# A change to a kernel

A Trainium2 kernel in raw Bass. Each change is traced through the code before it is run; then its result is given, and at the end why.

## The inputs

From the reference program:

~~~python
kernel_name = 'mk_flamingo_gated_d1_seqx_r4_33f162'
~~~

The reference program's inputs, by name, type and shape:

~~~text
x: float32 [4, 512, 512]
ctx_1024: float32 [4, 512, 256]
g_xattn: float32 [1]
g_ffn: float32 [1]
L0_xattn_in_proj_w: float32 [512, 256]
L0_xattn_conv_w: float32 [512, 4]
L0_xattn_conv_b: float32 [512]
L0_xattn_x_proj_w: float32 [48, 512]
L0_xattn_dt_proj_w: float32 [512, 16]
L0_xattn_dt_proj_b: float32 [512]
L0_xattn_A_log: float32 [512, 16]
L0_xattn_D: float32 [512]
L0_ffn_w1: float32 [2048, 512]
L0_ffn_g1: float32 [512]
L0_ffn_w2: float32 [2048, 512]
L0_ffn_g2: float32 [512]
L0_ffn_w3: float32 [512, 2048]
L0_ffn_g3: float32 [2048]
~~~

## The kernel

This version passes the check below. Parts that the changes do not touch are left out, as marked.

~~~python
from contextlib import ExitStack
import numpy as np
import concourse.bass as bass
from concourse import mybir
F32 = mybir.dt.float32
BF16 = mybir.dt.bfloat16
F16 = mybir.dt.float16
F8 = mybir.dt.float8e4
ALU = mybir.AluOpType
ACT = mybir.ActivationFunctionType
AX = mybir.AxisListType
P = 128
B, L, D = 4, 512, 512
DM, NS, DR, DC = 256, 16, 16, 4
H = 2048
ET = D // P
Q = 4
NH = NS // 4
KQ = B * ET
LAG_A, LAG_B, LAG_C, LAG_D, LAG_E = 4, 5, 6, 7, 8
FIRST = KQ - LAG_C
NB = 5
XB = 3
WCH = 12
MAGIC = float(1.5 * 2**23)
OFFSET16 = 1536.0
QMAGIC = MAGIC + float(np.float16(OFFSET16).view(np.uint16))
ALPHA_AT = 15
TERN_AT = 9
ARTANH_HALF = 0.5493061443340549
LN_EPS, RMS_EPS = 1e-5, 1e-8
# ... lines 32 to 78 left out
ORDER = ring_order()
RING = {job: n for n, job in enumerate(ORDER)}
def abs_chunks(s):
    if s >= 8:
        return []
    k, q = divmod(s, Q)
    return {0: [6 * k], 1: [6 * k + 1], 2: [6 * k + 2, 6 * k + 3], 3: [6 * k + 4, 6 * k + 5]}[q]
def flamingo_block(nc, x, ctx_in, g_xattn, g_ffn, in_proj_w, conv_w, conv_b, x_proj_w, dt_proj_w, dt_proj_b,
                   A_log, D_skip, w1, g1, w2, g2, w3, g3, out):
    scratch = nc.dram_tensor("bc_scratch", [B, 2 * NS, L], F32).ap()
    with ExitStack() as ctx:
        def sb(name, shape, dt=F32):
            return ctx.enter_context(nc.sbuf_tensor(name, shape, dt))
        def psum(name, shape, dt=F32):
            return ctx.enter_context(nc.psum_tensor(name, shape, dt))
        def sem(name):
            return ctx.enter_context(nc.semaphore(name))
# ... lines 96 to 131 left out
        b_rep = sb("b_rep", [P, 2, NH, L])
        c_rep = sb("c_rep", [P, NH, L])
        dA = sb("dA", [P, 2, NH, L])
        hb = sb("hb", [P, 4, NH, L])
        yz = sb("yz", [P, L])
        work = sb("work", [P, L])
# ... lines 138 to 147 left out
        am = sb("am", [P, 2])
        aq = sb("aq", [P, 2])
        deq = sb("deq", [P, 2, 2])
        a12T = sb("a12T", [P, 2, ET, P], BF16)
        h = sb("h", [P, 2, H])
        h_ss = sb("h_ss", [P, 3])
        h_max = sb("h_max", [P, 2])
        h_sc = sb("h_sc", [P, 6])
        h_deq = sb("h_deq", [P, 1])
        hT = sb("hT", [P, H // P, P], BF16)
        ring = [psum(f"ring{j}", [P, 512]) for j in range(NB)]
        dl_ps = psum("dl_ps", [P, L])
        du_ps = psum("du_ps", [P, L])
        y_ps = psum("y_ps", [P, L])
        ld_ctx = sem("ld_ctx")
        ld_win = sem("ld_win")
        ld_small = sem("ld_small")
        ld_alog = sem("ld_alog")
        ld_gate = sem("ld_gate")
        ld_g = sem("ld_g")
        ld_xt = [sem(f"ld_xt{j}") for j in range(2)]
        ld_x1 = [sem(f"ld_x1_{j}") for j in range(XB)]
        ld_w = [sem(f"ld_w{j}") for j in range(2)]
        sc_out = sem("sc_out")
        ld_b = [sem(f"ld_b{j}") for j in range(2)]
        ld_c = sem("ld_c")
        st_out = [sem(f"st_out{j}") for j in range(XB)]
        full = [sem(f"ring_full{j}") for j in range(NB)]
        pool_seq = sem("pool_seq")
        dve_seq = sem("dve_seq")
        masks = sem("masks")
        ident16_done = sem("ident16_done")
        a_done = sem("a_done")
        gate_done = sem("gate_done")
        win_done = sem("win_done")
        ctxT_done = sem("ctxT_done")
        tap_done = sem("tap_done")
        conv_done = sem("conv_done")
        u_done = sem("u_done")
        xdbl_done = sem("xdbl_done")
        sp_relu = sem("sp_relu")
        sp_w = sem("sp_w")
        sp_log = sem("sp_log")
        sp_corr = sem("sp_corr")
        sp_log1p = sem("sp_log1p")
        delta_done = sem("delta_done")
        act_seq = sem("act_seq")
        du_done = sem("du_done")
        skip_done = sem("skip_done")
        dl_bc = sem("dl_bc")
        du_bc = sem("du_bc")
        exp_done = sem("exp_done")
        dbu_done = sem("dbu_done")
        scan_done = sem("scan_done")
        hc_done = sem("hc_done")
        sum_done = sem("sum_done")
        y_done = sem("y_done")
        yz_done = sem("yz_done")
        x1_done = sem("x1_done")
        zvar = sem("zvar")
        zrstd = sem("zrstd")
        zbias = sem("zbias")
        z_done = sem("z_done")
        fvar = sem("fvar")
        frstd = sem("frstd")
        fbias = sem("fbias")
        xn_done = sem("xn_done")
        a_mul = sem("a_mul")
        a_scale = sem("a_scale")
        a_quant = sem("a_quant")
        aT_done = sem("aT_done")
        silu_done = sem("silu_done")
        deq_done = sem("deq_done")
        h_done = sem("h_done")
        hss_done = sem("hss_done")
        h_mul = sem("h_mul")
        h_ms = sem("h_ms")
        h_rstd = sem("h_rstd")
        h_scale = sem("h_scale")
        h_quant = sem("h_quant")
        hT_dve = sem("hT_dve")
        hT_act = sem("hT_act")
        o_done = sem("o_done")
        w_abs = sem("w_abs")
        w_scale = sem("w_scale")
        w_tern = sem("w_tern")
        wT_done = sem("wT_done")
        w_tot = sem("w_tot")
        w_mean = sem("w_mean")
        at_ln = sem("at_ln")
        def bank(job):
            return ring[RING[job] % NB]
        def filled(eng, job):
            eng.wait_ge(full[RING[job] % NB], RING[job] // NB + 1)
        def freed_by(job):
            kind, i = job[0], job[1]
            c = job[2] if len(job) > 2 else 0
            return {
                "winT": (win_done, i + 1), "xprojT": (win_done, 3), "dtwT": (win_done, 4),
                "ctxT": (ctxT_done, 2 * i + c + 1), "inproj": (conv_done, ET * i + c + 1),
                "xproj": (xdbl_done, i + 1), "dt": (sp_relu, i + 1), "yzT": (x1_done, i + 1),
                "aT": (aT_done, i + 1), "gate": (silu_done, 4 * i + c + 1), "up": (h_done, 4 * i + c + 1),
                "hT": (hT_act if c else hT_dve, i + 1), "down": (o_done, i + 1),
                "wsum": (w_mean, 1), "wT": (wT_done, 4 * i + c + 1),
            }[kind]
        def bank16(job):
            return bank(job)[:, :].bitcast(F16)
        def low_half(words):
            return words.bitcast(F16).rearrange("p (d half) -> p d half", half=2)[:, :, 0]
        def chunk_src(c):
            m, r = divmod(c, 4)
            if m < 2:
                w = (w1, w2)[m]
                return w[512 * r:512 * (r + 1), :].rearrange("(t p) d -> p t d", p=P)
            return w3[P * r:P * (r + 1), :].rearrange("p (t d) -> p t d", d=512)
        def chunk_buf(j):
            return h[:, j % 2, :].rearrange("p (t d) -> p t d", t=4)
        def chunk_ld(j):
            return ld_w[j % 2], 16 * (j // 2 + 1)
        def wT_dst(c, i):
            m, r = divmod(c, 4)
            if m < 2:
                return (w1T, w2T)[m][:, i, 512 * r:512 * (r + 1)]
            return w3T[:, 4 * i:4 * i + 4, P * r:P * (r + 1)]
        def wT_src(c, i):
            part = bank(("wT", c, i))[:, :]
            return part if c < 8 else part.rearrange("p (a d) -> p a d", a=4)
        block = ctx.enter_context(nc.Block())
        @block.sync
        def _(sp):
            sp.dma_start(gates[:, 0:1], g_xattn.partition_broadcast(P)).then_inc(ld_gate, 16)
            sp.dma_start(gates[:, 1:2], g_ffn.partition_broadcast(P)).then_inc(ld_gate, 16)
            sp.dma_start(ctx_nat[:, :, :], ctx_in[0].rearrange("(t p) d -> p t d", p=P)).then_inc(ld_ctx, 16)
            win_nat = hb[:, 0, 0:2, :].rearrange("p a (t d) -> p (a t) d", d=DM)
            sp.dma_start(win_nat, in_proj_w.rearrange("(t p) d -> p t d", p=P)).then_inc(ld_win, 16)
            sp.dma_start(hb[0:DR + 2 * NS, 1, 0, :], x_proj_w).then_inc(ld_win, 16)
            sp.dma_start(hb[:, 2, 0, 0:ET * DR].rearrange("p (t r) -> p t r", r=DR),
                         dt_proj_w.rearrange("(t p) r -> p t r", p=P)).then_inc(ld_win, 16)
            sp.dma_start(conv_col[:, :, :], conv_w.rearrange("(t p) c -> p t c", p=P)).then_inc(ld_small, 16)
            with nc.allow_non_contiguous_dma(reason="channel vectors as columns"):
                for col, vec in ((convb_col, conv_b), (dtb_col, dt_proj_b), (d_col, D_skip)):
                    sp.dma_start(col[:, :], vec.rearrange("(t p) -> p t", p=P)).then_inc(ld_small, 16)
                for lo in range(4):
                    sp.dma_start(a_neg[32 * lo:32 * lo + 32, :, :],
                                 A_log.rearrange("(k e) n -> e k n", e=32)[:, :, NH * lo:NH * (lo + 1)])\
                      .then_inc(ld_alog, 16)
            def load_b(b):
                sp.wait_ge(xdbl_done, b + 1)
                sp.dma_start(scratch[b], xdbl[DR:DR + 2 * NS, :]).then_inc(sc_out, 16)
                sp.wait_ge(sc_out, 16 * (b + 1))
                if b >= 2:
                    sp.wait_ge(dbu_done, 16 * (b - 1))
                for lo in range(4):
                    sp.dma_start(b_rep[32 * lo:32 * lo + 32, b % 2, :, :],
                                 scratch[b, NH * lo:NH * (lo + 1), :].partition_broadcast(32))\
                      .then_inc(ld_b[b % 2], 16)
            def load_c(b):
                if b >= 1:
                    sp.wait_ge(hc_done, 16 * b)
                for lo in range(4):
                    sp.dma_start(c_rep[32 * lo:32 * lo + 32, :, :],
                                 scratch[b, NS + NH * lo:NS + NH * (lo + 1), :].partition_broadcast(32))\
                      .then_inc(ld_c, 16)
            def load_x1(b):
                if b >= XB:
                    sp.wait_ge(st_out[b % XB], 16 * ET * (b // XB))
                sp.dma_start(x1[:, b % XB, :, :], x[b].rearrange("(t p) d -> p t d", p=P)).then_inc(ld_x1[b % XB], 16)
            def load_xt(k):
                b, et = divmod(k, ET)
                if k >= 2:
                    sp.wait_ge(yz_done, k - 1)
                sp.dma_start(xt[:, k % 2, :], x[b, P * et:P * (et + 1), :]).then_inc(ld_xt[k % 2], 16)
            def load_chunk(j):
                if 2 <= j < WCH + 2:
                    sp.wait_ge(w_abs, j - 1)
                if j >= WCH + 2:
                    filled(sp, ("wT", j - WCH - 2, 3))
                sp.dma_start(chunk_buf(j), chunk_src(j % WCH)).then_inc(chunk_ld(j)[0], 16)
            def store_out(ft):
                b, t = divmod(ft, ET)
                sp.wait_ge(o_done, ft + 1)
                sp.dma_start(out[b, P * t:P * (t + 1), :], x1[:, b % XB, t, :]).then_inc(st_out[b % XB], 16)
            sp.wait_ge(ctxT_done, 2)
            sp.dma_start(ctx_nat[:, :, :], ctx_in[1].rearrange("(t p) d -> p t d", p=P)).then_inc(ld_ctx, 16)
            load_xt(0)
            load_b(0)
            load_c(0)
            load_x1(0)
            load_xt(1)
            load_chunk(0)
            load_chunk(1)
            for g, dst in ((g1, g1b), (g2, g2b), (g3, g3b)):
                sp.dma_start(dst[:, :], g.partition_broadcast(P)).then_inc(ld_g, 16)
            for k in range(KQ):
                b, et = divmod(k, ET)
                if et == 0 and b + 2 < B:
                    sp.wait_ge(ctxT_done, 2 * (b + 2))
                    sp.dma_start(ctx_nat[:, :, :], ctx_in[b + 2].rearrange("(t p) d -> p t d", p=P))\
                      .then_inc(ld_ctx, 16)
                for q in range(Q):
                    s = Q * k + q
                    if q == 1 and k >= LAG_E:
                        store_out(k - LAG_E)
                    if q == 2 and 1 <= k and k + 1 < KQ:
                        load_xt(k + 1)
                    for c in abs_chunks(s):
                        load_chunk(c + 2)
                    if TERN_AT < s < TERN_AT + WCH - 1:
                        load_chunk(s - TERN_AT + WCH + 1)
                    if et == ET - 1 and b + 1 < B:
                        if q == 1:
                            load_b(b + 1)
                        if q == 2:
                            load_x1(b + 1)
# ... lines 362 to 369 left out
        def _(pool):
            g = nc.gpsimd
            n = [0]
            def link(ins):
                n[0] += 1
                ins.then_inc(pool_seq, 1)
                pool.wait_ge(pool_seq, n[0])
            link(g.memset(ident[:, :], 0.0))
            g.affine_select(out=ident[:, :], in_=ident[:, :], compare_op=ALU.not_equal, fill=1.0, base=0,
# ... lines 379 to 386 left out
            for j in range(2):
                g.memset(dA[:, j, :, 0:1], 0.0).then_inc(masks, 1)
            link(g.memset(sel_s[:, :], 0.0))
            for lo in range(4):
                link(g.affine_select(out=sel_s[:, :], in_=sel_s[:, :], compare_op=ALU.not_equal, fill=1.0,
                                     base=-32 * lo, pattern=[[-1, 32]], channel_multiplier=1))
            g.memset(ones[:, :], 1.0).then_inc(masks, 1)
            g.memset(half_neg[:, :], -0.5).then_inc(masks, 1)
            g.memset(minus_magic[:, :], -MAGIC).then_inc(masks, 1)
            def mul_du(k):
                pool.wait_ge(sp_log1p, k + 1)
                g.tensor_tensor(delta[:, k % 2, :], delta[:, k % 2, :], skip[:, k % 2, :], ALU.add)\
                 .then_inc(delta_done, 1)
                pool.wait_ge(delta_done, k + 1)
                pool.wait_ge(u_done, ET * (k // ET + 1))
                if k >= 2:
                    pool.wait_ge(du_bc, Q * (k - 1))
                g.tensor_tensor(du[:, k % 2, :], delta[:, k % 2, :], u[:, k % ET, :], ALU.mult).then_inc(du_done, 1)
            def mul_gains(ft):
                pool.wait_ge(xn_done, ft + 1)
                if ft == 0:
                    pool.wait_ge(ld_g, 16 * 3)
                g.tensor_tensor(a12[:, 0, :], a12[:, 1, :], g1b[:, :], ALU.mult).then_inc(a_mul, 1)
                pool.wait_ge(a_mul, 2 * ft + 1)
                g.tensor_tensor(a12[:, 1, :], a12[:, 1, :], g2b[:, :], ALU.mult).then_inc(a_mul, 1)
            def gated_y(k):
                pool.wait_ge(y_done, k + 1)
                pool.wait_ge(z_done, k + 1)
                g.tensor_tensor(yz[:, :], yz[:, :], xt[:, k % 2, :], ALU.mult).then_inc(yz_done, 1)
            def h_gain(ft, i):
                half = slice(H // 2 * i, H // 2 * (i + 1))
                pool.wait_ge(hss_done, 2 * ft + i + 1)
                g.tensor_tensor(h[:, ft % 2, half], h[:, ft % 2, half], g3b[:, half], ALU.mult).then_inc(h_mul, 1)
            def hidden_rstd(ft):
                pool.wait_ge(h_ms, ft + 1)
                g.tensor_tensor(h_sc[:, 1:2], h_sc[:, 0:1], half_neg[:, :], ALU.pow).then_inc(h_rstd, 1)
            def row_rstd(ft):
                pool.wait_ge(fvar, ft + 1)
                g.tensor_tensor(fsc[:, 1:2], fsc[:, 0:1], half_neg[:, :], ALU.pow).then_inc(frstd, 1)
            for k in range(KQ):
                b, et = divmod(k, ET)
                fta, ftb, ftc = k - LAG_A, k - LAG_B, k - LAG_C
                for q in range(Q):
                    s = Q * k + q
                    if q == 1 and k >= 1:
                        gated_y(k - 1)
                    if q in (1, 2) and ftc >= 0:
                        h_gain(ftc, q - 1)
                    if q == 3:
                        if k + 1 < KQ:
                            mul_du(k + 1)
                        if fta >= 0:
                            row_rstd(fta)
                        if ftc >= 0:
                            hidden_rstd(ftc)
                    pool.wait_ge(scan_done, s + 1)
                    if s % 16 == 0:
                        pool.wait_ge(ld_c, 64 * (b + 1))
                    g.tensor_tensor(hb[:, s % 4, :, :], hb[:, s % 4, :, :], c_rep[:, :, :], ALU.mult)\
                     .then_inc(hc_done, 1)
                    if q == 0:
                        pool.wait_ge(zvar, k + 1)
                        g.tensor_tensor(zsc[:, 1:2], zsc[:, 0:1], half_neg[:, :], ALU.pow).then_inc(zrstd, 1)
                        if ftb >= 0:
                            mul_gains(ftb)
            mul_gains(FIRST + 1)
            gated_y(KQ - 1)
            h_gain(FIRST, 0)
            for ft in range(FIRST, KQ):
                h_gain(ft, 1)
                hidden_rstd(ft)
                if ft == FIRST:
                    row_rstd(ft + 2)
                if ft + 2 < KQ:
                    mul_gains(ft + 2)
                if ft + 3 < KQ:
                    row_rstd(ft + 3)
                if ft + 1 < KQ:
                    h_gain(ft + 1, 0)
        @block.scalar
        def _(act):
            a = nc.scalar
            n = [0]
            EXP_LN = "natural_log_exp_and_others"
            act.wait_ge(ld_gate, 32)
            a.activation(gates[:, :], gates[:, :], ACT.Tanh).then_inc(gate_done, 1)
            a.preload_act_table_set(EXP_LN)
            def copy_out(job, dst, src, done):
                filled(act, job)
                a.activation(dst, src, ACT.Copy).then_inc(done, 1)
            for i in range(2):
                copy_out(("winT", i), w_inT[:, i, :], bank(("winT", i))[:, :], win_done)
            copy_out(("xprojT", 0), w_xT[:, :, :],
                     bank(("xprojT", 0))[:, 0:ET * (DR + 2 * NS)].rearrange("p (t r) -> p t r", t=ET), win_done)
            copy_out(("dtwT", 0), w_dtT[:, :], bank(("dtwT", 0))[0:DR, :], win_done)
            def ctx_evac(b):
                for i in range(2):
                    copy_out(("ctxT", b, i), ctxT[:, i, :], bank(("ctxT", b, i))[:, :], ctxT_done)
            def tap(b, et):
                job, m = ("inproj", b, et), ET * b + et
                filled(act, job)
                if m == 0:
                    act.wait_ge(ld_small, 64)
                if b >= 1:
                    act.wait_ge(du_done, m - ET + 1)
                    act.wait_ge(skip_done, m - ET + 1)
                a.activation(u[:, et, :], bank(job)[:, :], ACT.Identity, bias=convb_col[:, et:et + 1],
                             scale=conv_col[:, et, DC - 1:DC]).then_inc(tap_done, 1)
            def silu_u(b, et):
                act.wait_ge(conv_done, ET * b + et + 1)
                a.activation(u[:, et, :], u[:, et, :], ACT.Silu).then_inc(u_done, 1)
            def xproj_evac(b):
                job = ("xproj", b)
                filled(act, job)
                if b >= 1:
                    act.wait_ge(sc_out, 16 * b)
                a.activation(xdbl[:, :], bank(job)[0:DR + 2 * NS, :], ACT.Copy).then_inc(xdbl_done, 1)
            def a_link(ins):
                n[0] += 1
                ins.then_inc(act_seq, 1)
                act.wait_ge(act_seq, n[0])
# ... lines 508 to 529 left out
            def skip_mul(k):
                et = k % ET
                act.wait_ge(delta_done, k + 1)
                a.activation(skip[:, k % 2, :], u[:, et, :], ACT.Copy, scale=d_col[:, et:et + 1]).then_inc(skip_done, 1)
            def exps(s):
                act.wait_ge(dl_bc, s + 1)
                if s == 0:
                    act.wait_ge(a_done, 2)
                    act.wait_ge(masks, 7)
                if s >= 2:
                    act.wait_ge(scan_done, s - 1)
                for i in range(NH):
                    ins = a.activation(dA[:, s % 2, i, 1:L], dl_ps[:, 1:L], ACT.Exp,
                                       scale=a_neg[:, s % 16, i:i + 1])
                ins.then_inc(exp_done, 1)
            def gate_silu(ft, c):
                job = ("gate", ft, c)
                filled(act, job)
                act.wait_ge(deq_done, ft + 1)
                a.activation(h[:, ft % 2, 512 * c:512 * c + 512], bank(job)[:, :], ACT.Silu,
                             scale=deq[:, ft % 2, 0:1]).then_inc(silu_done, 1)
            def normalise(ft):
                act.wait_ge(fbias, ft + 1)
                if ft >= 1:
                    filled(act, ("aT", ft - 1))
                a.activation(a12[:, 1, :], x1[:, (ft // ET) % XB, ft % ET, :], ACT.Identity,
                             bias=fsc[:, 2:3], scale=fsc[:, 1:2]).then_inc(xn_done, 1)
            def quant(ft):
                act.wait_ge(a_scale, ft + 1)
                for i in range(2):
                    a.activation(a12[:, i, :], a12[:, i, :], ACT.Copy, bias=QMAGIC,
                                 scale=aq[:, i:i + 1]).then_inc(a_quant, 1)
# ... lines 562 to 573 left out
            def quant_hidden(ft):
                act.wait_ge(h_scale, ft + 1)
                for i in range(2):
                    half = h[:, ft % 2, H // 2 * i:H // 2 * (i + 1)]
                    a.activation(half, half, ACT.Copy, bias=QMAGIC, scale=h_sc[:, 4:5]).then_inc(h_quant, 1)
            def evac_aT(ft):
                filled(act, ("aT", ft))
                a.activation(a12T[:, :, :, :].rearrange("p m a b -> p (m a b)"), bank16(("aT", ft)), ACT.Copy,
                             bias=-OFFSET16).then_inc(aT_done, 1)
            def square_sum(ft, i):
                act.wait_ge(h_done, 4 * ft + 2 * (i + 1))
                act.wait_ge(sp_log1p, min(ft + LAG_C + 1, KQ))
                if ft >= 1:
                    act.wait_ge(h_ms, ft)
                if 2 * ft + i > 0:
                    act.wait_ge(hss_done, 2 * ft + i)
                a.activation(squares, h[:, ft % 2, H // 2 * i:H // 2 * (i + 1)], ACT.Square,
                             accum_out=h_ss[:, i:i + 1]).then_inc(hss_done, 1)
            def evac_hT(ft):
                job = ("hT", ft, 1)
                filled(act, job)
                a.activation(hT[:, 8:16, :].rearrange("p a b -> p (a b)"), bank16(job), ACT.Copy, bias=-OFFSET16)\
                 .then_inc(hT_act, 1)
# ... lines 597 to 686 left out
        @block.vector
        def _(dve):
            v = nc.vector
            n = [0]
            def mark(ins):
                n[0] += 1
                ins.then_inc(dve_seq, 1)
                return n[0]
            def after(count):
                dve.wait_ge(dve_seq, count)
            def link(ins):
                after(mark(ins))
            def conv_tap(b, et, shift):
                job, m = ("inproj", b, et), ET * b + et
                dve.wait_ge(tap_done, m + 1)
                filled(dve, job)
                return v.scalar_tensor_tensor(u[:, et, shift:L], bank(job)[:, 0:L - shift],
                                              conv_col[:, et, DC - 1 - shift:DC - shift], u[:, et, shift:L],
                                              ALU.mult, ALU.add)
            dve.wait_ge(a_done, 1)
            v.tensor_scalar(a_neg[:, :, :], a_neg[:, :, :], -1.0, None, ALU.mult).then_inc(a_done, 1)
            for et in range(ET):
                for shift in (1, 2):
                    link(conv_tap(0, et, shift))
                conv_tap(0, et, 3).then_inc(conv_done, 1)
            def lost_digits(k):
                dve.wait_ge(sp_w, k + 1)
                v.scalar_tensor_tensor(delta[:, k % 2, :], du[:, k % 2, :], -1.0, delta[:, k % 2, :],
                                       ALU.add, ALU.subtract).then_inc(sp_corr, 1)
            def log1p(k):
                dve.wait_ge(sp_corr, k + 1)
                dve.wait_ge(sp_log, k + 1)
                v.tensor_tensor(delta[:, k % 2, :], work[:, :], delta[:, k % 2, :], ALU.subtract).then_inc(sp_log1p, 1)
            lost_digits(0)
            log1p(0)
            dve.wait_ge(sp_log1p, 1)
            v.tensor_tensor(delta[:, 0, :], delta[:, 0, :], skip[:, 0, :], ALU.add).then_inc(delta_done, 1)
            dve.wait_ge(delta_done, 1)
            dve.wait_ge(u_done, 1)
            v.tensor_tensor(du[:, 0, :], delta[:, 0, :], u[:, 0, :], ALU.mult).then_inc(du_done, 1)
            def add_input(s):
                b = s // 16
                dve.wait_ge(du_bc, s + 1)
                if s % 16 == 0:
                    dve.wait_ge(ld_b[b % 2], 64 * (b // 2 + 1))
                if s >= 4:
                    dve.wait_ge(sum_done, (s - 4) // 2 + 1)
                v.tensor_tensor(hb[:, s % 4, :, :], du_ps[:, :].unsqueeze(1).to_broadcast([P, NH, L]),
                                b_rep[:, b % 2, :, :], ALU.mult).then_inc(dbu_done, 1)
            def scan(s):
                dve.wait_ge(exp_done, s + 1)
                dve.wait_ge(dbu_done, s + 1)
                flat = hb[:, s % 4, :, :].rearrange("p a l -> p (a l)")
                v.tensor_tensor_scan(flat, dA[:, s % 2, :, :].rearrange("p a l -> p (a l)"), flat, 0.0,
                                     ALU.mult, ALU.add).then_inc(scan_done, 1)
            def evac_magic(job, dst, signal):
                filled(dve, job)
                v.tensor_scalar(dst, bank16(job), -OFFSET16, None, ALU.add).then_inc(signal, 1)
            def mul_up(ft, c):
                job = ("up", ft, c)
                filled(dve, job)
                dve.wait_ge(silu_done, 4 * ft + c + 1)
                dst = h[:, ft % 2, 512 * c:512 * c + 512]
                v.scalar_tensor_tensor(dst, bank(job)[:, :], deq[:, ft % 2, 1:2], dst, ALU.mult, ALU.mult).then_inc(h_done, 1)
            def add_scan(k):
                bb, e2 = divmod(k, ET)
                job = ("yzT", k)
                filled(dve, job)
                if k == 0:
                    dve.wait_ge(gate_done, 1)
                if e2 == 0:
                    dve.wait_ge(ld_x1[bb % XB], 16 * (bb // XB + 1))
                dst = x1[:, bb % XB, :, P * e2:P * (e2 + 1)]
                v.scalar_tensor_tensor(dst, bank(job)[:, :].rearrange("p (t e) -> p t e", e=P),
                                       gates[:, 0:1], dst, ALU.mult, ALU.add).then_inc(x1_done, 1)
            def row_stats(ft):
                if ft % ET == 0:
                    dve.wait_ge(x1_done, ET * (ft // ET + 1))
                return v.bn_stats(fst[:, :], x1[:, (ft // ET) % XB, ft % ET, :])
            def row_var():
                v.tensor_scalar(fsc[:, 0:1], fmv[:, 1:2], 1.0 + RMS_EPS, RMS_EPS * LN_EPS,
                                ALU.mult, ALU.add).then_inc(fvar, 1)
            def row_bias(ft):
                dve.wait_ge(frstd, ft + 1)
                v.tensor_scalar(fsc[:, 2:3], fmv[:, 0:1], fsc[:, 1:2], -1.0, ALU.mult, ALU.mult).then_inc(fbias, 1)
            def quant_scales(ft, between):
                dve.wait_ge(a_mul, 2 * ft + 2)
                red = mark(v.tensor_reduce(am[:, :], a12[:, :, :], AX.X, ALU.max, apply_absolute_value=True))
                between(0)
                after(red)
                clip = mark(v.tensor_scalar(am[:, :], am[:, :], 1e-4, 1.0 / 127.0, ALU.max, ALU.mult))
                between(1)
                after(clip)
                v.reciprocal(aq[:, :], am[:, :]).then_inc(a_scale, 1)
                if ft >= 2:
                    dve.wait_ge(silu_done, 4 * (ft - 1))
                    dve.wait_ge(h_done, 4 * (ft - 1))
                v.tensor_tensor(deq[:, ft % 2, :], am[:, :], alpha[:, 0:2], ALU.mult)\
                 .then_inc(deq_done, 1)
            def weight_scales():
                dve.wait_ge(w_abs, WCH)
                v.tensor_reduce(wtot[:, :], wsum[:, :].rearrange("p (m c) -> p m c", c=4), AX.X, ALU.add)\
                 .then_inc(w_tot, 1)
                filled(dve, ("wsum", 0))
                v.tensor_scalar(wm[:, :], bank(("wsum", 0))[:, 0:3], 1.0 / (H * D), None, ALU.mult).then_inc(w_mean, 1)
                dve.wait_ge(w_mean, 1)
                link(v.tensor_scalar(at[:, 0, :], wm[:, :], RMS_EPS, None, ALU.add))
                link(v.tensor_scalar(at[:, 1, :], at[:, 0, :], 2 * ARTANH_HALF, None, ALU.mult))
                v.reciprocal(w_inv[:, :], at[:, 1, :])
                link(v.tensor_scalar(at[:, 2, :], wm[:, :], -1.0, 1.0, ALU.mult, ALU.add))
                link(v.reciprocal(at[:, 3, :], at[:, 2, :]))
                v.scalar_tensor_tensor(at[:, 5, :], wm[:, :], 1.0, at[:, 3, :], ALU.add, ALU.mult).then_inc(w_scale, 1)
                link(v.tensor_tensor(at[:, 4, :], wm[:, :], wm[:, :], ALU.mult))
            def alpha_small():
                link(v.tensor_scalar(at[:, 1, :], at[:, 4, :], 1.0 / 17.0, None, ALU.mult))
                for odd in (15, 13, 11, 9, 7, 5, 3):
                    link(v.scalar_tensor_tensor(at[:, 1, :], at[:, 1, :], 1.0 / odd, at[:, 4, :], ALU.add, ALU.mult))
                link(v.scalar_tensor_tensor(alpha[:, :], at[:, 1, :], 1.0, wm[:, :], ALU.add, ALU.mult))
                link(v.tensor_scalar(at_mask[:, :], wm[:, :], 0.25, None, ALU.is_ge))
            def alpha_large():
                dve.wait_ge(at_ln, 1)
                link(v.tensor_scalar(at[:, 7, :], at[:, 6, :], 0.5, None, ALU.mult))
                link(v.copy_predicated(alpha[:, :], at_mask[:, :], at[:, 7, :]))
                dve.wait_ge(gate_done, 1)
                link(v.tensor_tensor(alpha[:, 2:3], alpha[:, 2:3], gates[:, 1:2], ALU.mult))
            def add_skip(k):
                dve.wait_ge(sum_done, 2 * (k + 1))
                dve.wait_ge(skip_done, k + 1)
                if k >= 1:
                    filled(dve, ("yzT", k - 1))
                v.tensor_tensor(yz[:, :], y_ps[:, :], skip[:, k % 2, :], ALU.add).then_inc(y_done, 1)
            def output(ft):
                b, t = divmod(ft, ET)
                job = ("down", ft)
                filled(dve, job)
                dst = x1[:, b % XB, t, :]
                v.scalar_tensor_tensor(dst, bank(job)[:, :], h_deq[:, :], dst, ALU.mult, ALU.add).then_inc(o_done, 1)
            def hidden_deq(ft):
                if ft >= 1:
                    dve.wait_ge(o_done, ft)
                link(v.tensor_scalar(h_deq[:, :], h_sc[:, 3:4], alpha[:, 2:3], 1.0 / 127.0, ALU.mult, ALU.mult))
            def square_total(ft):
                dve.wait_ge(hss_done, 2 * (ft + 1))
                return mark(v.tensor_tensor(h_ss[:, 2:3], h_ss[:, 0:1], h_ss[:, 1:2], ALU.add))
            def mean_square(ft):
                v.tensor_scalar(h_sc[:, 0:1], h_ss[:, 2:3], 1.0 / H, RMS_EPS, ALU.mult, ALU.add).then_inc(h_ms, 1)
            def hidden_max(ft, i):
                dve.wait_ge(h_mul, 2 * ft + i + 1)
                return mark(v.tensor_reduce(h_max[:, i:i + 1], h[:, ft % 2, H // 2 * i:H // 2 * (i + 1)], AX.X, ALU.max,
                                            apply_absolute_value=True))
            def hidden_scales(ft, between):
                after(hidden_max(ft, 1))
                link(v.tensor_tensor(h_sc[:, 2:3], h_max[:, 0:1], h_max[:, 1:2], ALU.max))
                dve.wait_ge(h_rstd, ft + 1)
                clip = mark(v.tensor_scalar(h_sc[:, 3:4], h_sc[:, 2:3], h_sc[:, 1:2], 1e-4, ALU.mult, ALU.max))
                between()
                after(clip)
                link(v.reciprocal(h_sc[:, 5:6], h_sc[:, 3:4]))
                v.tensor_scalar(h_sc[:, 4:5], h_sc[:, 5:6], h_sc[:, 1:2], 127.0, ALU.mult, ALU.mult)\
                 .then_inc(h_scale, 1)
            def evac_hT(ft):
                evac_magic(("hT", ft, 0), hT[:, 0:8, :].rearrange("p a b -> p (a b)"), hT_dve)
            def evac_aT(ft):
                evac_magic(("aT", ft), a12T[:, :, :, :].rearrange("p m a b -> p (m a b)"), aT_done)
            for k in range(KQ):
# ... lines 852 to 854 left out
                for q in range(Q):
# ... lines 856 to 859 left out
                    if q == 2 and ftc >= 0:
                        ss = square_total(ftc)
                        hidden_max(ftc, 0)
                    scan(s)
                    if q == 0 and fte >= 0:
                        output(fte)
                    if q == 0:
                        dve.wait_ge(ld_xt[k % 2], 16 * (k // 2 + 1))
                        st = mark(v.bn_stats(zst[:, :], xt[:, k % 2, :]))
                        if nxt:
                            taps = mark(conv_tap(b + 1, et, 1))
                        after(st)
                        st = mark(v.bn_aggr(zmv[:, :], zst[:, :]))
                        if nxt:
                            after(taps)
                            taps = mark(conv_tap(b + 1, et, 2))
                        after(st)
                        if k >= 1:
                            dve.wait_ge(z_done, k)
                        v.tensor_scalar(zsc[:, 0:1], zmv[:, 1:2], LN_EPS, None, ALU.add).then_inc(zvar, 1)
                        if nxt:
                            after(taps)
                            conv_tap(b + 1, et, 3).then_inc(conv_done, 1)
                        if ftd >= 0:
                            hidden_deq(ftd)
                    if q == 1:
                        if ftc >= 0:
                            mul_up(ftc, 2)
                            mul_up(ftc, 3)
                        dve.wait_ge(zrstd, k + 1)
                        v.tensor_scalar(zsc[:, 2:3], zmv[:, 0:1], zsc[:, 1:2], -1.0, ALU.mult, ALU.mult)\
                         .then_inc(zbias, 1)
                        if ftb >= 0:
                            quant_scales(ftb, lambda i: evac_hT(ftd) if ftd >= 0 and i == 0 else None)
                    if q == 2:
                        if ftc >= 0:
                            after(ss)
                            mean_square(ftc)
                        if k >= 1:
                            add_scan(k - 1)
                        if fta >= 0:
                            st = mark(row_stats(fta))
                        if k + 1 < KQ:
                            lost_digits(k + 1)
                        if fta >= 0:
                            after(st)
                            st = mark(v.bn_aggr(fmv[:, :], fst[:, :]))
                        if k + 1 < KQ:
                            log1p(k + 1)
                        if fta >= 0:
                            after(st)
                            row_var()
                    if q == 3:
                        if ftb >= 0:
                            mul_up(ftb, 0)
                        if ftc >= 0:
                            hidden_scales(ftc, lambda: row_bias(fta))
                        elif fta >= 0:
                            row_bias(fta)
                        if ftb >= 0:
                            mul_up(ftb, 1)
                    if TERN_AT <= s < TERN_AT + WCH:
                        c = s - TERN_AT
                        dve.wait_ge(*chunk_ld(WCH + c))
                        v.tensor_scalar(h[:, c % 2, :], h[:, c % 2, :], w_inv[:, c // 4:c // 4 + 1], MAGIC,
                                        ALU.mult, ALU.add).then_inc(w_tern, 1)
                    if s == TERN_AT - 1:
                        weight_scales()
                    if s == ALPHA_AT:
                        alpha_small()
                        alpha_large()
            output(FIRST - 2)
            add_skip(KQ - 1)
            quant_scales(FIRST + 1, lambda i: None)
            for ft in range(FIRST, KQ + 1):
                if ft < KQ:
                    mul_up(ft, 2)
                    mul_up(ft, 3)
                hidden_deq(ft - 1)
                evac_hT(ft - 1)
                if ft + 1 < KQ:
                    evac_aT(ft + 1)
                if ft < KQ:
                    ss = square_total(ft)
                    hidden_max(ft, 0)
                    after(ss)
                    mean_square(ft)
                if ft == FIRST:
                    add_scan(KQ - 1)
                    link(row_stats(ft + 2))
                    link(v.bn_aggr(fmv[:, :], fst[:, :]))
                    row_var()
                if ft + 1 < KQ:
                    mul_up(ft + 1, 0)
                    mul_up(ft + 1, 1)
                if ft == FIRST:
                    row_bias(ft + 2)
                if ft < KQ:
                    hidden_scales(ft, lambda: None)
                if ft + 3 < KQ:
                    link(row_stats(ft + 3))
                    link(v.bn_aggr(fmv[:, :], fst[:, :]))
                    row_var()
                if ft + 2 < KQ:
                    quant_scales(ft + 2, lambda i: None)
                if ft + 3 < KQ:
                    row_bias(ft + 3)
                output(ft - 1)
        @block.tensor
        def _(pe):
            mm, tr = nc.tensor.matmul, nc.tensor.transpose
            def take(job):
                n = RING[job]
                if n >= NB:
                    pe.wait_ge(*freed_by(ORDER[n - NB]))
                return bank(job), full[n % NB]
            def transpose4(job, src, rows=P, cols=P, step=P):
                dst, done = take(job)
                for t in range(4):
                    ins = tr(dst[0:cols, step * t:step * t + rows], src(t), ident[0:rows, 0:rows])
                ins.then_inc(done, 1)
            pe.wait_ge(masks, 1)
            pe.wait_ge(ld_win, 48)
            win_nat = hb[:, 0, 0:2, :].rearrange("p a (t d) -> p (a t) d", d=DM)
            for i in range(2):
                transpose4(("winT", i), lambda t: win_nat[:, t, P * i:P * (i + 1)])
            transpose4(("xprojT", 0), lambda t: hb[0:48, 1, 0, P * t:P * (t + 1)], rows=48, step=48)
            transpose4(("dtwT", 0), lambda t: hb[:, 2, 0, DR * t:DR * (t + 1)], cols=DR)
            def ctx_transpose(b):
                pe.wait_ge(ld_ctx, 16 * (b + 1))
                for i in range(2):
                    transpose4(("ctxT", b, i), lambda t: ctx_nat[:, t, P * i:P * (i + 1)])
            def in_proj(b, et):
                pe.wait_ge(ctxT_done, 2 * (b + 1))
                if b == 0:
                    pe.wait_ge(win_done, 2)
                dst, done = take(("inproj", b, et))
                for i in range(2):
                    ins = mm(dst[:, :], w_inT[:, i, P * et:P * (et + 1)], ctxT[:, i, :], start=(i == 0), stop=(i == 1))
                ins.then_inc(done, 1)
            def x_proj(b, ets):
                job = ("xproj", b)
                dst, done = take(job) if 0 in ets else (bank(job), full[RING[job] % NB])
                pe.wait_ge(win_done, 3)
                for et in ets:
                    pe.wait_ge(u_done, ET * b + et + 1)
                    ins = mm(dst[0:DR + 2 * NS, :], w_xT[:, et, :], u[:, et, :], start=(et == 0), stop=(et == ET - 1))
                if ET - 1 in ets:
                    ins.then_inc(done, 1)
            def dt_proj(k):
                et = k % ET
                dst, done = take(("dt", k))
                pe.wait_ge(win_done, 4)
                pe.wait_ge(xdbl_done, k // ET + 1)
                mm(dst[:, :], w_dtT[:, P * et:P * (et + 1)], xdbl[0:DR, :], start=True, stop=True).then_inc(done, 1)
            def bcast_delta(s):
                k, q = divmod(s, Q)
                pe.wait_ge(delta_done, k + 1)
                if s == 0:
                    pe.wait_ge(masks, 2)
                if s >= 1:
                    pe.wait_ge(exp_done, s)
                mm(dl_ps[:, :], sel_q[:, q, :], delta[:, k % 2, :], start=True, stop=True).then_inc(dl_bc, 1)
            def bcast_du(s):
                k, q = divmod(s, Q)
                pe.wait_ge(du_done, k + 1)
                if s >= 1:
                    pe.wait_ge(dbu_done, s)
                mm(du_ps[:, :], sel_q[:, q, :], du[:, k % 2, :], start=True, stop=True).then_inc(du_bc, 1)
            def sum_states(p):
                k = p // 2
                pe.wait_ge(hc_done, 2 * p + 2)
                if p % 2 == 0 and k >= 1:
                    pe.wait_ge(y_done, k)
                for i in range(NH):
                    for s in (2 * p, 2 * p + 1):
                        q = s % Q
                        ins = mm(y_ps[32 * q:32 * q + 32, :], sel_s[:, :], hb[:, s % 4, i, :],
                                 start=(i == 0), stop=(i == NH - 1))
                ins.then_inc(sum_done, 1)
            def gate_up(ft, c):
                if ft == 0 and c == 0:
                    pe.wait_ge(wT_done, 4 * WCH)
                pe.wait_ge(aT_done, ft + 1)
                for m, (name, w) in enumerate((("gate", w1T), ("up", w2T))):
                    dst, done = take((name, ft, c))
                    for t in range(ET):
                        ins = mm(dst[:, :], a12T[:, m, t, :], w[:, t, 512 * c:512 * (c + 1)],
                                 start=(t == 0), stop=(t == ET - 1))
                    ins.then_inc(done, 1)
            def transpose_w(s):
                if not TERN_AT < s <= TERN_AT + WCH:
                    return
                c = s - TERN_AT - 1
                pe.wait_ge(w_tern, c + 1)
                for i in range(4):
                    transpose4(("wT", c, i), lambda t: chunk_buf(c)[:, t, P * i:P * (i + 1)] if c < 8
                               else chunk_buf(c)[:, i, P * t:P * (t + 1)])
            ctx_transpose(0)
            for et in range(ET):
                in_proj(0, et)
            x_proj(0, range(ET))
            dt_proj(0)
            bcast_delta(0)
            bcast_du(0)
            ctx_transpose(1)
            pe.wait_ge(masks, 7)
            pe.wait_ge(ident16_done, 1)
            def transpose_hidden(ft):
                for j in range(2):
                    pe.wait_ge(h_quant, 2 * ft + j + 1)
                    take(("hT", ft, j))
                    for t in range(8):
                        ins = tr(bank16(("hT", ft, j))[:, P * t:P * (t + 1)],
                                 low_half(h[:, ft % 2, P * (8 * j + t):P * (8 * j + t + 1)]), ident16[:, :])
                    ins.then_inc(full[RING["hT", ft, j] % NB], 1)
            def transpose_yz(k):
                pe.wait_ge(yz_done, k + 1)
                transpose4(("yzT", k), lambda t: yz[:, P * t:P * (t + 1)])
            def transpose_rows(ft):
                take(("aT", ft))
                for i in range(2):
                    pe.wait_ge(a_quant, 2 * ft + i + 1)
                    for t in range(4):
                        ins = tr(bank16(("aT", ft))[:, P * (4 * i + t):P * (4 * i + t + 1)],
                                 low_half(a12[:, i, P * t:P * (t + 1)]), ident16[:, :])
                ins.then_inc(full[RING["aT", ft] % NB], 1)
            def down(ft):
                pe.wait_ge(hT_dve, ft + 1)
                pe.wait_ge(hT_act, ft + 1)
                dst, done = take(("down", ft))
                for t in range(H // P):
                    ins = mm(dst[:, :], hT[:, t, :], w3T[:, t, :], start=(t == 0), stop=(t == H // P - 1))
                ins.then_inc(done, 1)
            for k in range(KQ):
# ... lines 1095 to 1097 left out
                for q in range(Q):
# ... lines 1099 to 1144 left out
                    if s == TERN_AT - 1:
                        dst, done = take(("wsum", 0))
                        pe.wait_ge(w_tot, 1)
                        mm(dst[:, 0:3], ones[:, :], wtot[:, :], start=True, stop=True).then_inc(done, 1)
            sum_states(2 * KQ - 1)
# ... lines 1150 to 1161 left out
_INS = ['x', 'ctx_1024', 'g_xattn', 'g_ffn', 'L0_xattn_in_proj_w', 'L0_xattn_conv_w', 'L0_xattn_conv_b',
        'L0_xattn_x_proj_w', 'L0_xattn_dt_proj_w', 'L0_xattn_dt_proj_b', 'L0_xattn_A_log', 'L0_xattn_D',
        'L0_ffn_w1', 'L0_ffn_g1', 'L0_ffn_w2', 'L0_ffn_g2', 'L0_ffn_w3', 'L0_ffn_g3']
_OUTS = [((4, 512, 512), 'float32')]
def kernel(**inputs):
# ... lines 1167 to 1172 left out
    for name in _INS:
        a = _np.ascontiguousarray(inputs[name])
        arrays[f"in_{name}_dram"] = a
        args.append(nc.dram_tensor(f"in_{name}_dram", a.shape, _mybir.dt.from_np(a.dtype), kind="ExternalInput").ap())
    for i, (shape, dtype) in enumerate(_OUTS):
        dt = _mybir.dt.from_np(_np.dtype(dtype))
        args.append(nc.dram_tensor(f"out_{i}_dram", shape, dt, kind="ExternalOutput").ap())
# ... lines 1180 to 1184 left out
~~~

## The check

Each version is built for the chip and then run in the instruction-level simulator with its race detector on. The run must end, and the outputs must be finite and agree with the reference within bounds. A version can fail by a data race, a semaphore race, a deadlock, NaN or inf, wrong values, a read of memory that it has not written, or a refusal by the build. The simulator fills memory that was never written with NaN and refuses most reads of bytes that still belong to an earlier tile. The race detector takes semaphore waits and drains, with what follows from them, as order. Queue order serves between TensorE's matmuls and transposes, except in the row-tile case below; on another engine it does not order a compute instruction's write after an earlier compute instruction's read, whatever the distance. It also counts as data races, when nothing orders them, two engines on one PSUM bank and 32-partition quadrant, reads included; two matmuls from different row tiles of one tiling mode into one bank and quadrant; and two Pool instructions in which different Q7 cores both read or both write the same 16 partitions, the cores being counted from each operand's start partition. A wait on an engine's compute instruction covers its earlier compute instructions. Most reads of SBUF or PSUM bytes last written under another tensor's name are refused, padding included.

## Change 1, to the kernel above

~~~diff
--- before.py
+++ after.py
@@ -200,6 +200,7 @@
         dbu_done = sem("dbu_done")
         scan_done = sem("scan_done")
         hc_done = sem("hc_done")
+        hc_dve = sem("hc_dve")
         sum_done = sem("sum_done")
         y_done = sem("y_done")
         yz_done = sem("yz_done")
@@ -303,7 +304,8 @@
                       .then_inc(ld_b[b % 2], 16)
             def load_c(b):
                 if b >= 1:
-                    sp.wait_ge(hc_done, 16 * b)
+                    sp.wait_ge(hc_done, 12 * b)
+                    sp.wait_ge(hc_dve, 4 * b)
                 for lo in range(4):
                     sp.dma_start(c_rep[32 * lo:32 * lo + 32, :, :],
                                  scratch[b, NS + NH * lo:NS + NH * (lo + 1), :].partition_broadcast(32))\
@@ -439,11 +441,12 @@
                             row_rstd(fta)
                         if ftc >= 0:
                             hidden_rstd(ftc)
-                    pool.wait_ge(scan_done, s + 1)
-                    if s % 16 == 0:
-                        pool.wait_ge(ld_c, 64 * (b + 1))
-                    g.tensor_tensor(hb[:, s % 4, :, :], hb[:, s % 4, :, :], c_rep[:, :, :], ALU.mult)\
-                     .then_inc(hc_done, 1)
+                    if q < Q - 1:
+                        pool.wait_ge(scan_done, s + 1)
+                        if s % 16 == 0:
+                            pool.wait_ge(ld_c, 64 * (b + 1))
+                        g.tensor_tensor(hb[:, s % 4, :, :], hb[:, s % 4, :, :], c_rep[:, :, :], ALU.mult)\
+                         .then_inc(hc_done, 1)
                     if q == 0:
                         pool.wait_ge(zvar, k + 1)
                         g.tensor_tensor(zsc[:, 1:2], zsc[:, 0:1], half_neg[:, :], ALU.pow).then_inc(zrstd, 1)
@@ -739,6 +742,10 @@
                 flat = hb[:, s % 4, :, :].rearrange("p a l -> p (a l)")
                 v.tensor_tensor_scan(flat, dA[:, s % 2, :, :].rearrange("p a l -> p (a l)"), flat, 0.0,
                                      ALU.mult, ALU.add).then_inc(scan_done, 1)
+            def mul_c(s):
+                dve.wait_ge(scan_done, s + 1)
+                dve.wait_ge(ld_c, 64 * (s // 16 + 1))
+                v.tensor_tensor(hb[:, s % 4, :, :], hb[:, s % 4, :, :], c_rep[:, :, :], ALU.mult).then_inc(hc_dve, 1)
             def evac_magic(job, dst, signal):
                 filled(dve, job)
                 v.tensor_scalar(dst, bank16(job), -OFFSET16, None, ALU.add).then_inc(signal, 1)
@@ -912,6 +919,7 @@
                     if q == 3:
                         if ftb >= 0:
                             mul_up(ftb, 0)
+                        mul_c(s)
                         if ftc >= 0:
                             hidden_scales(ftc, lambda: row_bias(fta))
                         elif fta >= 0:
@@ -1028,7 +1036,9 @@
                 mm(du_ps[:, :], sel_q[:, q, :], du[:, k % 2, :], start=True, stop=True).then_inc(du_bc, 1)
             def sum_states(p):
                 k = p // 2
-                pe.wait_ge(hc_done, 2 * p + 2)
+                pe.wait_ge(hc_done, 3 * k + 2 + p % 2)
+                if p % 2 == 1:
+                    pe.wait_ge(hc_dve, k + 1)
                 if p % 2 == 0 and k >= 1:
                     pe.wait_ge(y_done, k)
                 for i in range(NH):
~~~

### Trace

1. Hunks in order.
- A new semaphore `hc_dve`.
- `load_c`: `hc_done >= 16*b` becomes `hc_done >= 12*b` plus `hc_dve >= 4*b`. This guards `c_rep`.
- Pool loop: the hb·c product, its `scan_done` wait and its `ld_c` wait now run only for q = 0, 1, 2.
- `mul_c(s)` on the vector engine: waits `scan_done` and `ld_c`, multiplies `hb[:, s % 4]` by `c_rep` in place, increments `hc_dve`.
- `mul_c(s)` is called at q == 3, after `mul_up(ftb, 0)` and before `hidden_scales`.
- `sum_states`: `hc_done >= 3*k + 2 + p % 2`, and for odd p also `hc_dve >= k + 1`.

2. Counts in `sum_states`. Pool now increments `hc_done` three times per k, at s = 4k, 4k+1, 4k+2.
- p = 0 (k = 0) reads s = 0, 1 and needs 2; the wait is 2.
- p = 1 reads s = 2, 3: Pool's third product gives 3, the wait is 3, and `hc_dve >= 1` covers s = 3.
- p = 16 (k = 8) reads s = 32, 33: 24 + 2 = 26, the wait is 26. p = 17 needs 27 and `hc_dve` 9.
- p = 31 (k = 15) reads s = 62, 63: the waits are 48 and 16, and the totals are 48 and 16.
Each sum is gated by exactly its two products.

3. Counts in `load_c`. Batch b starts at k = 4b, so batches before it hold 4b trips: 12b Pool products and 4b vector products. For b = 1 the waits are 12 and 4, and for b = 3 they are 36 and 12. Both engines have finished reading the old `c_rep` before the DMAs overwrite it.

4. Does `mul_c` read `c_rep` of the right batch? At s = 3 it waits `ld_c >= 64`; at s = 19, 128; at s = 63, 256. Each batch adds 4·16 = 64. The next batch's DMAs cannot be issued until `hc_dve` reaches 4(b+1), which follows all four `mul_c` waits of the batch. No early completion of a later batch can fill the count, so no semaphore race appears. `hc_done` and `hc_dve` each have one producing engine.

5. Hazards on hb slot 3. `scan(s)` writes the slot, and `mul_c` waits `scan_done >= s + 1`. That is needed: the Trainium skill warns that a vector instruction reading what the preceding one wrote is not made safe by the drain. The next writer is `add_input(s + 4)`, behind `dve.wait_ge(sum_done, (s - 4) // 2 + 1)`. For s = 7 that is `sum_done >= 2`, meaning p = 1, whose PE reads waited on `hc_dve >= 1`. Write after read is ordered through PE. Pool no longer touches slot 3. PE's read follows `hc_dve`.

6. Is the instruction legal? All operands are SBUF fp32, [P, NH, L], the same views Pool used, and both inputs start at partition 0. That avoids the hang the skill describes for two SBUF inputs in different quadrants. The second read interface is shared with Pool, which costs time only. The fp32 multiply is the same, so values should not move.

7. Waits removed from Pool. At q == 3 Pool lost `scan_done >= 4k + 4`. What followed it on Pool is the next trip's q == 0 product, with its own `scan_done >= 4k + 5`, which covers earlier vector work. After the loop come `mul_gains(11)`, behind `xn_done`, `gated_y(15)`, behind `y_done` and `z_done`, and `h_gain(10, 0)`, behind `hss_done`. For a12, did the vector reduce of ft = 10 finish before `mul_gains(11)` writes? ACT's `normalise(11)` waits `filled(act, ("aT", 10))`, which needs `a_quant`, which needs `a_scale` issued after that reduce. It did. The `ld_c` wait sat at s % 16 == 0, which is q = 0, so it survives.

8. Deadlock through `add_input`. The lines that call it (856 to 859) are left out, but none is printed after `scan(s)` in the step, so it comes before. At step 4k+3 it cannot have waited on the pair (4k+2, 4k+3) even in the old code, since that pair needs a scan issued later in the same step. From step 4k+4 on, `mul_c(4k+3)` is already issued. This loop closes.

9. Deadlock through `ld_c` on the vector queue. Could SP's `load_c(b)` need vector work after step 16b+3? The call itself is not printed. Its waits need only steps up to 16b−1. Pool's product at 16b needed the load before, and `add_input(16b + 4)` needs that product through `sum_done`, so the vector engine already depended on the load at almost the same place.

10. Deadlock through `mul_up(ftb, 0)`. `mul_c(4k+3)` now sits behind it, so `sum_states(2k+1)` depends on `gate_up(ftb, 0)` and on `silu_done`. Does PE issue that `gate_up` after `sum_states(2k+1)`? The PE calls (1099 to 1144) are left out. Printed hints: the last sum, `sum_states(2 * KQ - 1)`, stands after the loop, so odd sums are issued late, apparently in the following trip. In the last trip ftb = 10, and the vector engine performs `mul_up(10, 0)` and `mul_up(10, 1)` inside the loop, which suggests their matmuls are in PE's loop too, before that sum. PE also cannot run far ahead of a vector engine held there: `bcast_du(s)` waits `dbu_done >= s`. The order is likely right but not proved by printed lines.

11. The same question on ACT: `gate_silu(ftb, 0)` could stand behind an `exps` whose `bcast_delta` PE issues after the odd sum. An `exps(s')` with s' beyond 4k+5 needs `scan(4k+4)` or later, which would already have stalled the old code, so only s' of 4k+4 or 4k+5 remains. ACT's loop is left out as well; nothing printed shows such an order.

12. Consumers of the sum: `add_skip(k)` waits `sum_done >= 2(k + 1)`. The last is `add_skip(15)`, after the loop and after `mul_c(63)`. Any `add_skip(k)` in the left-out lines must already follow `scan(4k+3)`, and the call is not among the lines printed after it in step 4k+3, so it falls in a later step, after `mul_c`.

13. Weighing. Counts, hazards, batch reloads and operand rules all close. The residual risk is a cycle by the new placement behind `mul_up(ftb, 0)`, with PE and ACT order unseen; the hints point against it. The riskiest access is the in-place write of hb slot 3, closed by `pe.wait_ge(hc_dve, k + 1)` and the `sum_done` wait in `add_input`. A pass is forecast, with a deadlock as the chief alternative.

Verdict before the run: it passes the check (chance of passing: 81 in 100).

### Result

The version passed the check. It also gave the right result on a Trainium2 chip.

## Why change 1 passed

A near version failed with a semaphore race:

~~~text
SemaphoreRace: DVE (I-2331) increments semaphore 151:hc_done from 3 to 4 and is not ordered after PE (I-4185)'s wait for it >= 2, which can be met by Pool (I-286) (incremented it to 2) and also by this update: on hardware the wait may pass after either.
~~~

From that version to this one:

~~~diff
--- before.py
+++ after.py
@@ -201,4 +201,5 @@
         scan_done = sem("scan_done")
         hc_done = sem("hc_done")
+        hc_dve = sem("hc_dve")
         sum_done = sem("sum_done")
         y_done = sem("y_done")
@@ -304,5 +305,6 @@
             def load_c(b):
                 if b >= 1:
-                    sp.wait_ge(hc_done, 16 * b)
+                    sp.wait_ge(hc_done, 12 * b)
+                    sp.wait_ge(hc_dve, 4 * b)
                 for lo in range(4):
                     sp.dma_start(c_rep[32 * lo:32 * lo + 32, :, :],
@@ -744,5 +746,5 @@
                 dve.wait_ge(scan_done, s + 1)
                 dve.wait_ge(ld_c, 64 * (s // 16 + 1))
-                v.tensor_tensor(hb[:, s % 4, :, :], hb[:, s % 4, :, :], c_rep[:, :, :], ALU.mult).then_inc(hc_done, 1)
+                v.tensor_tensor(hb[:, s % 4, :, :], hb[:, s % 4, :, :], c_rep[:, :, :], ALU.mult).then_inc(hc_dve, 1)
             def evac_magic(job, dst, signal):
                 filled(dve, job)
@@ -1035,5 +1037,7 @@
             def sum_states(p):
                 k = p // 2
-                pe.wait_ge(hc_done, 2 * p + 2)
+                pe.wait_ge(hc_done, 3 * k + 2 + p % 2)
+                if p % 2 == 1:
+                    pe.wait_ge(hc_dve, k + 1)
                 if p % 2 == 0 and k >= 1:
                     pe.wait_ge(y_done, k)
~~~

The easiest place to break was the gate in `sum_states`, since two engines now make the products it sums. The line that keeps it right is `mul_c`'s `.then_inc(hc_dve, 1)`. Pool alone raises `hc_done`, three times per k, and the vector engine alone raises `hc_dve`, once per k.

The waits were recounted to match: `3 * k + 2 + p % 2`, and `hc_dve, k + 1` for odd p. For p = 0 that is 2, which only Pool's products for s = 0 and 1 can supply. `load_c` is recounted likewise to `12 * b` and `4 * b`.

The near version put both engines on `hc_done` and kept `2 * p + 2`. Its message says PE's wait for `>= 2` can be met by Pool (I-286) or by DVE (I-2331). The latter is likely `mul_c(3)`: it waits on `scan_done` and `ld_c`, not on Pool's products. Pool's s = 0 plus that increment could make 2 while slot 1 of `hb` is still unmultiplied, so PE would sum the wrong states. That ordering on a chip is not run.

The deciding rule is the message's: an update ordered neither after a wait nor after the increments that the wait counted must not be able to meet it. Slot 3 is held by `pe.wait_ge(hc_dve, k + 1)` before PE reads it, and by `add_input`'s `sum_done` wait before it is rewritten.

The trace in hindsight. The forecast was right. Step 4 decided it with "`hc_done` and `hc_dve` each have one producing engine", backed by step 2's counts. Recounted: p = 16 needs 26, p = 17 needs 27 and 9, p = 31 needs 48 and 16, all equal to what the producers give. `load_c(3)` needs 36 and 12, also equal.



Steps 10 and 11 rested on left-out PE and ACT lines and left a cycle through `mul_up(ftb, 0)` open. The run ended with the right result, so no such cycle exists. Steps 8, 9 and 12 also leaned on calls not printed, and the result agrees with them.

To carry over. When part of a stream of products moves to a second engine, give that engine its own semaphore and recount every wait on the old one, here in `sum_states` and `load_c`. A single count that two unordered engines can fill in more than one way does not tell which product is done.
